# A change to a kernel

A Trainium2 kernel in raw Bass. Each change is traced through the code before it is run; then its result is given, and at the end why.

## The inputs

The reference program's inputs, by name, type and shape:

~~~text
x: float32 [8, 1024, 128]
adj: float32 [8, 1024, 1024]
nodemask: float32 [8, 1024]
L0_gnn_W: float32 [128, 128]
L0_gnn_a: float32 [4, 64]
L1_gnn_W: float32 [128, 128]
L1_gnn_b: float32 [128]
L1_gnn_a1: float32 [128]
L1_gnn_a2: float32 [128]
L1_gnn_att_b: float32 []
L2_gnn_W1: float32 [5, 128, 256]
L2_gnn_b1: float32 [5, 256]
L2_gnn_W2: float32 [5, 256, 128]
L2_gnn_b2: float32 [5, 128]
L2_gnn_fusion_w: float32 [5]
L3_gnn_W_q: float32 [128, 128]
L3_gnn_W_k: float32 [128, 128]
L3_gnn_W_v: float32 [128, 128]
L3_gnn_W_e: float32 [8, 1]
L3_gnn_W_o: float32 [128, 128]
~~~

## The kernel

This version passes the check below. Parts that the changes do not touch are left out, as marked.

~~~python
from contextlib import ExitStack
import concourse.bass as bass
import numpy as np
from concourse import mybir
ALU = mybir.AluOpType
ACT = mybir.ActivationFunctionType
F32 = mybir.dt.float32
BF16 = mybir.dt.bfloat16
AX_X = mybir.AxisListType.X
RMAX = bass.bass_isa.ReduceOp.max
P = 128
B, N, D = 8, 1024, 128
NT = N // P
HALF = 512
H0, D0 = 4, 32
C0 = 64
H3, D3 = 8, 16
C3 = 32
G, GN, DH = 5, 25, 256
GROUPS = [list(range(25)), [0, 1, 2, 3, 4, 5, 6, 7, 8], [0, 9, 10, 11, 12, 13, 14],
          [6, 7, 8, 12, 13, 14], [3, 4, 5, 9, 10, 11]]
SETUP_V = 24
BIG = float(2.0 ** 100)
EPS = 1e-5
TERMS = [(0, 0), (0, 1), (1, 0), (1, 1), (0, 2), (2, 0)]
KQ = D3 * len(TERMS)
SLOTS = 7
A_STAGES = (["load"] + [("adj", t) for t in range(NT)] + ["h0", "h0x", "tall", "tB", "v0"]
            + [s for g in range(2) for s in [("c", g, 0), ("c", g, 1)] + [("p0", g, t) for t in range(NT)]
               + [("o", g), ("y0", g)]]
            + ["mean0", "ln0", "h1", "s1"] + [("att1", t) for t in range(NT)] + ["y1", "mean1", "ln1", "x25", "sup1", "h25",
               "sup2", "o25", "f25", "mean2", "ln2", "negT"])
B_STAGES = (["x3", "x3T", "qk", "rest", "parts", "stack"] + [("max", t, c) for t in range(NT) for c in range(4)]
            + ["shift", "shift row"]
            + [s for g in range(2) for s in [("att", g, t, c) for t in range(NT) for c in range(2)] + [("end", g)]]
            + ["o3", "on", "z", "mean3", "ln3"])
def merged():
    order, a = [], 0
    for n in range(len(B_STAGES)):
        order.append(("B", B_STAGES[n]))
        while a < (len(A_STAGES) - 2) * (n + 1) // len(B_STAGES):
            order.append(("A", A_STAGES[a]))
            a += 1
    return order + [("A", s) for s in A_STAGES[a:]]
ORDER = merged()
def bank_plan():
    keys = [("max", k) for k in range(16 * NT)] + [("shift", 0)] + [("score", k) for k in range(16 * NT)]
    return ({key: 5 + n % 3 for n, key in enumerate(keys)},
            {key: keys[n - 3] if n >= 3 else None for n, key in enumerate(keys)})
BANK, BEFORE = bank_plan()
def build(nc, a):
    with ExitStack() as ctx:
        def sb(name, shape, dt=F32):
            return ctx.enter_context(nc.sbuf_tensor(name, shape, dt))
        def sem(name):
            return ctx.enter_context(nc.semaphore(name))
        ps = ctx.enter_context(nc.psum_tensor("ps", [P, 8, 512], F32))
        def banks(first, count):
            return ps[:, first:first + count, :].rearrange("p b n -> p (b n)")
        ident = sb("ident", [P, P])
# ... lines 61 to 75 left out
        web = sb("web", [P, H3])
# ... lines 77 to 117 left out
        adjb = sb("adjb", [P, 2, HALF])
        neg = sb("neg", [P, 2, N], BF16)
        negT = sb("negT", [P, NT, N], BF16)
        x3 = sb("x3", [P, NT, D])
        qk_all = sb("qk", [P, 2, H3 * N], BF16)
        qk = qk_all[0:KQ + 1].rearrange("p s (h n) -> p s h n", h=H3)
        qs, ks = qk[:, 0], qk[:, 1]
        ring = sb("ring", [P, SLOTS, N])
        flat = ring[:].rearrange("p a n -> p (a n)")
        parts = flat[:, 0:3 * N].bitcast(BF16).rearrange("p (s c n) -> p s c n", s=2, c=3)
        rest = ring[:, 3:5]
        junk = sb("junk", [P, 2, HALF], BF16)
        v3_all = sb("v3", [P, NT * H3 * (D3 + 1) + C3 - D3 - 1])
        v3 = v3_all[:, 0:NT * H3 * (D3 + 1)].rearrange("p (t h c) -> p t h c", t=NT, h=H3)
        mx = sb("mx", [P, 2, H3, NT])
        sh = sb("sh", [P, H3, NT])
        shT = sb("shT", [H3 * NT, P], BF16)
        oz = sb("oz", [P, 2, N])
        x3T, o3n = oz[:, 0], oz[:, 1].rearrange("p (t d) -> p t d", t=NT)
        den3 = sb("den3", [P, NT, H3])
        stat3 = sb("stat3", [P, NT, 6])
        mv3 = sb("mv3", [P, NT, 2])
        sd3 = sb("sd3", [P, NT])
        parts_d = nc.dram_tensor("qk_parts", [2, 3, P, N], BF16).ap()
# ... lines 142 to 148 left out
        PER, HEAD = {}, {}
        def signal(name, per=1, head=0):
            s = sem(name)
            PER[s], HEAD[s] = per, head
            return s
        weights_in = sem("weights_in")
        waits_alone = sem("waits_alone")
        setup_t = sem("setup_t")
        setup_v = sem("setup_v")
# ... lines 158 to 214 left out
        h25_ps = signal("h25_ps")
        h25_ok = signal("h25_ok", 2)
        sup2_ps = signal("sup2_ps")
        sup2_ok = signal("sup2_ok")
        o25_ps = signal("o25_ps")
        o25_ok = signal("o25_ok", G + 2)
        adjb_in = [signal(f"adjb_in_{n}", 16 * NT) for n in range(2)]
        neg_ok = signal("neg_ok", 2 * NT, head=2)
        x3T_ps = signal("x3T_ps")
        x3T_ok = signal("x3T_ok")
        qk_ps = signal("qk_ps", 2)
        v_ps = signal("v_ps")
        v3_ok = signal("v3_ok")
        part1_ok = signal("part1_ok", 2)
        rest_ok = signal("rest_ok", 2)
        part2_ok = signal("part2_ok", 2)
        part3_ok = signal("part3_ok", 2)
        parts_out = signal("parts_out", 32)
        stack_in = [signal(f"stack_in_{g}", 16 * 2 * len(TERMS), head=1) for g in range(2)]
        mxs_ps = signal("mxs_ps", 2 * H3 * NT)
        mx_ok = signal("mx_ok", 2 * H3 * NT, head=1)
        sh_ok = signal("sh_ok", 3)
        shT_ps = signal("shT_ps")
        shT_ok = signal("shT_ok")
        shift_in = signal("shift_in", 16)
        sc_ps = signal("sc_ps", 2 * H3 * NT, head=1)
        p3_ok = signal("p3_ok", 2 * H3 * NT)
        pv3 = signal("pv3", 2 * NT)
        oT3_ok = signal("oT3_ok", 2)
        o3_ps = signal("o3_ps", 2)
        den3_ok = signal("den3_ok", 2)
        on_ok = signal("on_ok", 2)
        onT_ps = signal("onT_ps")
        onT_ok = signal("onT_ok")
# ... lines 249 to 256 left out
        def at(eng, b, s, k):
            if isinstance(b, int):
                return PER[s] * b + k + HEAD[s]
            value = registers[eng]
            eng.reg_mul(value, b[0], PER[s])
            eng.reg_add(value, value, PER[s] * b[1] + k + HEAD[s])
            return value
        def of(array, b):
            return array[b] if isinstance(b, int) else array[b[0] + b[1]]
        x_d = a["x"].rearrange("b (t p) d -> b p t d", p=P)
        out_d = a["out"].rearrange("b (t p) d -> b p t d", p=P)
        names = ["L0_gnn_W", "L1_gnn_W", "L3_gnn_W_q", "L3_gnn_W_k", "L3_gnn_W_v", "L3_gnn_W_o"]
        def tiles(first):
            return banks(first, 2).rearrange("p (t n) -> p t n", t=NT)
        def threes():
            return [(n, ps[:, n, :], 3 * n, min(3, NT - 3 * n)) for n in range(3)]
        def unit(k):
            return k // (8 * NT), k // 8 % NT, k // 2 % 4, k % 2
        def max_unit(k):
            return k // (2 * H3), k // 2 % H3, k % 2
        registers = {eng: ctx.enter_context(eng.register(f"wait_value_{n}"))
                     for n, eng in enumerate([nc.sync, nc.gpsimd, nc.scalar, nc.vector, nc.tensor])}
        block = ctx.enter_context(nc.Block())
        def turns(eng, early, late):
            for _ in early(0):
                pass
            with eng.Fori(0, B - 1) as r:
                work = {"A": early((r, 1)), "B": late((r, 0))}
                coming = {which: next(work[which]) for which in work}
                for which, stage in ORDER:
                    if coming[which] == stage:
                        coming[which] = next(work[which], None)
                assert coming == {"A": None, "B": None}
            for _ in late(B - 1):
                pass
        @block.sync
        def _(sp):
            def load(dst, src, **how):
                sp.dma_start(dst, src, **how).then_inc(weights_in, 16)
            for n, name in enumerate(names):
                load(raw[:, n, :], a[name])
            load(ident[:], a["ident"])
            load(gpair[:], a["gpair"])
            load(grow[:], a["grow"])
            sp.wait_ge(setup_g, 1)
            for h in range(H0):
                for half in range(2):
# ... lines 304 to 316 left out
            for s in (adjT_ps, agr_ok, ln_ok, negT_ok, neg_ok, mx_ok, sc_ps, y3_ok, stored, *stack_in):
                sp.wait_ge(setup_v, SETUP_V).then_inc(s, HEAD[s])
            def early(b):
                yield "load"
                sp.wait_ge(ln_ok, at(sp, b, ln_ok, 0))
                sp.dma_start(xr[:], of(x_d, b)).then_inc(x_in, 16)
                for t in range(NT):
                    yield "adj", t
                    sp.wait_ge(adjT_ps, at(sp, b, adjT_ps, 2 * t - 2))
                    sp.wait_ge(agr_ok, at(sp, b, agr_ok, 1 if t >= 2 else 0))
                    sp.dma_start(adja[:, t % 2], of(a["adj"], b)[t * P:(t + 1) * P]).then_inc(adja_in[t % 2], 16)
            def late(b):
                yield "x3"
                def load_adj(t):
                    for half in range(2):
                        sp.wait_ge(neg_ok, at(sp, b, neg_ok, 2 * t + half - 1))
                        sp.dma_start(adjb[:, half], of(a["adj"], b)[t * P:(t + 1) * P, half * HALF:(half + 1) * HALF])\
                            .then_inc(adjb_in[half], 16)
                load_adj(0)
                yield "qk"
                load_adj(1)
                yield "parts"
                load_adj(2)
                yield "stack"
                for g in range(2):
                    sp.wait_ge(stack_in[g], at(sp, b, stack_in[g], 0))
                for side in range(2):
                    sp.wait_ge(part3_ok, at(sp, b, part3_ok, side + 1))
                    sp.dma_start(parts_d[side].rearrange("c p n -> p c n"), parts[:, side]).then_inc(parts_out, 16)
                sp.wait_ge(parts_out, at(sp, b, parts_out, 32))
                for g in range(2):
                    heads = slice(4 * g, 4 * g + 4)
                    for side in range(2):
                        for t, pair in enumerate(TERMS):
                            sp.dma_start(qk[D3 * t:D3 * t + D3, side, heads, :],
                                         parts_d[side, pair[side]].rearrange("(h d) n -> d h n", h=H3)[:, heads])\
                                .then_inc(stack_in[g], 16)
                for t in range(NT):
                    yield "max", t, 3
                    if t + 3 < NT:
                        load_adj(t + 3)
                yield "shift row"
                sp.wait_ge(shT_ok, at(sp, b, shT_ok, 1))
                sp.dma_start(qs[KQ:KQ + 1].rearrange("o h (t n) -> o (h t) n", n=P), shT[:]).then_inc(shift_in, 16)
                yield "ln3"
                sp.wait_ge(ln3_ok, at(sp, b, ln3_ok, NT))
                sp.dma_start(of(out_d, b), o3n).then_inc(stored, 16)
            turns(sp, early, late)
            sp.wait_ge(stored, at(sp, B, stored, 0))
        W_ALL = 16 * (len(names) + 3 + 2 * H0 + 3 + 1 + 1 + 4 + 2 + 1)
        @block.gpsimd
        def _(pool):
            pool.memset(ablk, 0.0).then_inc(setup_g, 1)
            pool.memset(ones[:], 1.0).then_inc(setup_g, 1)
            pool.memset(v0_all[:], 0.0).then_inc(setup_g, 1)
            pool.memset(v3_all[:], 0.0).then_inc(setup_g, 1)
            pool.memset(epst[:], EPS).then_inc(setup_g, 1)
            pool.memset(hx[:], 1.0).then_inc(setup_g, 1)
            pool.wait_ge(setup_g, 6)
            pool.memset(v3[:, :, :, D3:D3 + 1], 1.0).then_inc(setup_g, 1)
            pool.wait_ge(setup_v, SETUP_V)
            def early(b):
                yield "adj", 0
                pool.wait_ge(adja_in[0], at(pool, b, adja_in[0], 16))
                pool.wait_ge(ln_ok, at(pool, b, ln_ok, 0))
                pool.tensor_tensor(a25[:], adja[0:GN, 0, 0:GN], ident[0:GN, 0:GN], ALU.add).then_inc(agr_ok, 1)
                pool.wait_ge(agr_ok, at(pool, b, agr_ok, 1))
                pool.tensor_tensor(agr[:], a25[:].unsqueeze(1).broadcast_to([GN, G, GN]), gpair[:], ALU.mult)\
                    .then_inc(agr_ok, 1)
                first = b * NT if isinstance(b, int) else (b[0] + b[1]) * NT
                pool.tensor_copy(msk[:], maskall[:, bass.ds(first, NT)]).then_inc(mask_ok, 1)
                yield "tall"
                pool.wait_ge(tmax_ok, at(pool, b, tmax_ok, 1)).then_inc(waits_alone, 1)
                pool.partition_all_reduce(tall[:], tmx[:], P, RMAX).then_inc(tall_ok, 1)
                yield "v0"
                pool.wait_ge(tBE_ok, at(pool, b, tBE_ok, 2))
                pool.wait_ge(h0_ok, at(pool, b, h0_ok, 3))
                pool.tensor_tensor(v0[:, :, :, 0:D0], hx[:, :, 0:D].rearrange("p t (h d) -> p t h d", h=H0),
                                   tB[:].unsqueeze(3).broadcast_to([P, NT, H0, D0]), ALU.mult).then_inc(v0_ok, 1)
                pool.tensor_copy(v0[:, :, :, D0:D0 + 1], tB[:].unsqueeze(3)).then_inc(v0_ok, 1)
                for g in range(2):
                    yield "y0", g
# ... lines 399 to 402 left out
                    pool.tensor_tensor(
                        eh.rearrange("p t (h d) -> p t h d", h=2),
                        emp[:, :, 2 * g:2 * g + 2].unsqueeze(3).broadcast_to([P, NT, 2, D0]),
                        hsum[:, C0 * g:C0 * g + C0].rearrange("p (h d) -> p h d", h=2).unsqueeze(1)
                        .broadcast_to([P, NT, 2, D0]), ALU.mult).then_inc(eh_ok, 1)
            def late(b):
                def mask(t):
                    for half in range(2):
                        pool.wait_ge(adjb_in[half], at(pool, b, adjb_in[half], 16 * (t + 1)))
                        pool.wait_ge(mx_ok, at(pool, b, mx_ok, 2 * H3 * max(t - 1, 0))).then_inc(waits_alone, 1)
                        pool.tensor_scalar(neg[:, t % 2, half * HALF:(half + 1) * HALF], adjb[:, half], -1.0, BIG,
                                           ALU.add, ALU.mult).then_inc(neg_ok, 1)
                yield "x3"
                mask(0)
                yield "qk"
                mask(1)
                yield "parts"
                for side in range(2):
                    pool.wait_ge(part2_ok, at(pool, b, part2_ok, side + 1))
                    pool.tensor_tensor(parts[:, side, 2], rest[:, side], parts[:, side, 1], ALU.subtract)\
                        .then_inc(part3_ok, 1)
                for t in range(NT):
                    yield "max", t, 3
                    if t + 2 < NT:
                        mask(t + 2)
            turns(pool, early, late)
        @block.scalar
        def _(act):
            act.wait_ge(setup_v, 5)
            nc.scalar.activation(gw[:], gw[:], ACT.Exp).then_inc(setup_a, 1)
            act.wait_ge(setup_v, SETUP_V)
            def copy(out, in_, s, scale=1.0):
                nc.scalar.activation(out, in_, ACT.Copy, scale=scale).then_inc(s, 1)
            def early(b):
                def root(layer):
                    act.wait_ge(ln_aggr, at(act, b, ln_aggr, NT * (layer + 1)))
                    nc.scalar.activation(sd[:], mv[:, :, 1], ACT.Sqrt, bias=epst[:, 0:1]).then_inc(ln_root, 1)
# ... lines 440 to 503 left out
            def late(b):
                yield "x3T"
                act.wait_ge(x3T_ps, at(act, b, x3T_ps, 1))
                copy(x3T, banks(3, 2), x3T_ok)
                yield "qk"
                for side, scale in enumerate([0.25, 1.0]):
                    act.wait_ge(qk_ps, at(act, b, qk_ps, side + 1))
                    copy(parts[:, side, 0], banks(5 - 2 * side, 2), part1_ok, scale)
                yield "rest"
                for side in range(2):
                    act.wait_ge(rest_ok, at(act, b, rest_ok, side + 1))
                    copy(parts[:, side, 1], rest[:, side], part2_ok)
                yield "parts"
                act.wait_ge(v_ps, at(act, b, v_ps, 1))
                copy(v3[:, :, :, 0:D3], banks(5, 2).rearrange("p (t h d) -> p t h d", t=NT, h=H3), v3_ok)
                yield "shift"
                act.wait_ge(shT_ps, at(act, b, shT_ps, 1))
                copy(shT[:], banks(BANK["shift", 0], 1)[0:H3 * NT, 0:P], shT_ok)
                for g in range(2):
                    for t in range(NT):
                        for k in range(8 * (NT * g + t), 8 * (NT * g + t + 1)):
                            if k % 4 == 0:
                                yield "att", g, t, k % 8 // 4
                            n, half = k // 2, k % 2
                            act.wait_ge(sc_ps, at(act, b, sc_ps, k + 1))
                            if n >= SLOTS and half == 0:
                                act.wait_ge(pv3, at(act, b, pv3, (n - SLOTS) // 4 + 1))
                            nc.scalar.activation(ring[:, n % SLOTS, half * HALF:(half + 1) * HALF],
                                                 banks(BANK["score", k], 1), ACT.Exp).then_inc(p3_ok, 1)
                    yield "end", g
                    act.wait_ge(pv3, at(act, b, pv3, NT * (g + 1)))
                    if g == 1:
                        act.wait_ge(stored, at(act, b, stored, 0))
                    copy(oz[:, g], banks(3, 2), oT3_ok)
                yield "on"
                act.wait_ge(onT_ps, at(act, b, onT_ps, 1))
                copy(oz[:, 0], banks(3, 2), onT_ok)
                yield "mean3"
                act.wait_ge(ln3_aggr, at(act, b, ln3_aggr, NT))
                nc.scalar.activation(sd3[:], mv3[:, :, 1], ACT.Sqrt, bias=epst[:, 0:1]).then_inc(ln3_root, 1)
            turns(act, early, late)
        @block.vector
        def _(dve):
            steps = [0]
            def step(ins):
                ins.then_inc(setup_v, 1)
                steps[0] += 1
                dve.wait_ge(setup_v, steps[0])
# ... lines 552 to 580 left out
            def early(b):
                def means(layer, src):
                    for t in range(NT):
                        nc.vector.bn_stats(stats[:, t], src[:, t]).then_inc(ln_stats, 1)
                    dve.wait_ge(ln_stats, at(dve, b, ln_stats, NT * (layer + 1))).then_inc(waits_alone, 1)
                    for t in range(NT):
                        nc.vector.bn_aggr(mv[:, t], stats[:, t]).then_inc(ln_aggr, 1)
                def norm(layer, src, out):
                    dve.wait_ge(ln_root, at(dve, b, ln_root, layer + 1))
                    nc.vector.reciprocal(sd[:], sd[:]).then_inc(ln_rec, 1)
                    dve.wait_ge(ln_rec, at(dve, b, ln_rec, layer + 1))
                    for t in range(NT):
                        nc.vector.tensor_scalar(out[:, t], src[:, t], mv[:, t, 0:1], sd[:, t:t + 1],
                                                ALU.subtract, ALU.mult).then_inc(ln_ok, 1)
# ... lines 595 to 705 left out
                dve.wait_ge(y1_ok, at(dve, b, y1_ok, 3))
                nc.vector.tensor_tensor(yr[:], yr[:], xr[:], ALU.add).then_inc(y1_ok, 1)
                dve.wait_ge(y1_ok, at(dve, b, y1_ok, 4))
                means(1, yr)
# ... lines 710 to 713 left out
                nc.vector.tensor_tensor(h25, banks(0, 1)[:, 0:2 * G * GN].rearrange("p (g n) -> p g n", n=GN),
                                        b2a[:].unsqueeze(2).broadcast_to([P, 2 * G, GN]), ALU.add).then_inc(h25_ok, 1)
                dve.wait_ge(h25_ok, at(dve, b, h25_ok, 1))
                nc.vector.tensor_scalar(h25, h25, 0.0, None, ALU.max).then_inc(h25_ok, 1)
                yield "o25"
                dve.wait_ge(o25_ps, at(dve, b, o25_ps, 1))
                for g in range(G):
                    nc.vector.tensor_scalar(o25[:, g], banks(0, 2)[0:GN, g * D:(g + 1) * D], 0.0, gw[:, g:g + 1],
                                            ALU.max, ALU.mult).then_inc(o25_ok, 1)
                dve.wait_ge(o25_ok, at(dve, b, o25_ok, G))
                nc.vector.tensor_reduce(f25[:], o25[:].rearrange("p g d -> p d g"), AX_X, ALU.add).then_inc(o25_ok, 1)
                dve.wait_ge(o25_ok, at(dve, b, o25_ok, G + 1))
                nc.vector.tensor_tensor(xr[0:GN, 0], xr[0:GN, 0], f25[:], ALU.add).then_inc(o25_ok, 1)
                yield "mean2"
                dve.wait_ge(o25_ok, at(dve, b, o25_ok, G + 2))
# ... lines 729 to 731 left out
                norm(2, xr, x3)
                yield "negT"
                dve.wait_ge(sc_ps, at(dve, b, sc_ps, 0))
                nc.vector.tensor_scalar(negT[:], adjT[:], -1.0, BIG, ALU.add, ALU.mult).then_inc(negT_ok, 1)
            def late(b):
                def maximum(k):
                    t, h, half = max_unit(k)
                    dve.wait_ge(mx_ok, at(dve, b, mx_ok, max(k - 1, 0)))
                    dve.wait_ge(mxs_ps, at(dve, b, mxs_ps, k + 1)).then_inc(waits_alone, 1)
                    nc.vector.tensor_tensor_reduce(
                        out=junk[:, k % 2], in0=banks(BANK["max", k], 1), in1=neg[:, t % 2, half * HALF:(half + 1) * HALF],
                        scale=1.0, scalar=-3e38, op0=ALU.add, op1=ALU.max,
                        accum_out=mx[:, half, h, t:t + 1]).then_inc(mx_ok, 1)
                yield "qk"
                for side, scale in enumerate([0.25, 1.0]):
                    dve.wait_ge(part1_ok, at(dve, b, part1_ok, side + 1))
                    nc.vector.scalar_tensor_tensor(out=rest[:, side], in0=banks(5 - 2 * side, 2), scalar=scale,
                                                   in1=parts[:, side, 0], op0=ALU.mult, op1=ALU.subtract)\
                        .then_inc(rest_ok, 1)
                for t in range(NT):
                    for k in range(2 * H3 * t, 2 * H3 * (t + 1)):
                        if k % 4 == 0:
                            yield "max", t, k % 16 // 4
                        if k % 16 == 0:
                            dve.wait_ge(neg_ok, at(dve, b, neg_ok, 2 * t + 2))
                        maximum(k)
                yield "shift"
                wb = web[:].unsqueeze(2).broadcast_to([P, H3, NT])
                dve.wait_ge(mx_ok, at(dve, b, mx_ok, 2 * H3 * NT))
                nc.vector.tensor_tensor(sh[:], mx[:, 0], mx[:, 1], ALU.max).then_inc(sh_ok, 1)
                dve.wait_ge(sh_ok, at(dve, b, sh_ok, 1))
                nc.vector.tensor_tensor(sh[:], sh[:], wb, ALU.add).then_inc(sh_ok, 1)
                dve.wait_ge(sh_ok, at(dve, b, sh_ok, 2))
                nc.vector.tensor_tensor(sh[:], wb, sh[:], ALU.subtract).then_inc(sh_ok, 1)
                yield "o3"
                for g in range(2):
                    O3 = tiles(3 + 2 * g).rearrange("p t (h c) -> p t h c", c=C3)
                    heads = slice(4 * g, 4 * g + 4)
                    dve.wait_ge(o3_ps, at(dve, b, o3_ps, 2))
                    nc.vector.reciprocal(den3[:, :, heads], O3[:, :, :, D3]).then_inc(den3_ok, 1)
                    dve.wait_ge(den3_ok, at(dve, b, den3_ok, g + 1))
                    nc.vector.tensor_tensor(
                        o3n[:, :, C0 * g:C0 * g + C0].rearrange("p t (h d) -> p t h d", h=4), O3[:, :, :, 0:D3],
                        den3[:, :, heads].unsqueeze(3).broadcast_to([P, NT, 4, D3]), ALU.mult).then_inc(on_ok, 1)
                yield "z"
                dve.wait_ge(z_ps, at(dve, b, z_ps, 1))
                nc.vector.tensor_tensor(o3n, tiles(5), x3[:], ALU.add).then_inc(y3_ok, 1)
                yield "mean3"
                dve.wait_ge(y3_ok, at(dve, b, y3_ok, 1))
                for t in range(NT):
                    nc.vector.bn_stats(stat3[:, t], o3n[:, t]).then_inc(ln3_stats, 1)
                dve.wait_ge(ln3_stats, at(dve, b, ln3_stats, NT)).then_inc(waits_alone, 1)
                for t in range(NT):
                    nc.vector.bn_aggr(mv3[:, t], stat3[:, t]).then_inc(ln3_aggr, 1)
                yield "ln3"
                dve.wait_ge(ln3_root, at(dve, b, ln3_root, 1))
                nc.vector.reciprocal(sd3[:], sd3[:]).then_inc(ln3_rec, 1)
                dve.wait_ge(ln3_rec, at(dve, b, ln3_rec, 1))
                for t in range(NT):
                    nc.vector.tensor_scalar(o3n[:, t], o3n[:, t], mv3[:, t, 0:1], sd3[:, t:t + 1],
                                            ALU.subtract, ALU.mult).then_inc(ln3_ok, 1)
            turns(dve, early, late)
        @block.tensor
        def _(pe):
            mm, tr = nc.tensor.matmul, nc.tensor.transpose
            pe.wait_ge(weights_in, W_ALL)
            for n in range(len(names)):
                tr(banks(0, 2)[:, n * P:(n + 1) * P], raw[:, n], ident[:])
            tr(banks(2, 1)[:, 0:B * NT], mrow, ident[0:B * NT, 0:B * NT]).then_inc(setup_t, 1)
            pe.wait_ge(setup_v, 6)
            mm(banks(3, 1)[:, 0:2 * H0], w0t, ablk, start=True, stop=True)
            mm(banks(3, 1)[:, 16:18], raw[:, 1], acol[:, 0:2], start=True, stop=True)
            mm(banks(3, 1)[0:1, 32:34], acol[:, 2:3], acol[:, 0:2], start=True, stop=True).then_inc(setup_t, 1)
            pe.wait_ge(setup_v, SETUP_V)
            pe.wait_ge(setup_g, 7)
            def turn_x(first, x, s):
                for t in range(NT):
                    last = tr(banks(first, 2)[:, t * P:(t + 1) * P], x[:, t], ident[:])
                last.then_inc(s, 1)
            def early(b):
# ... lines 812 to 900 left out
                yield "x25"
                pe.wait_ge(ln_ok, at(pe, b, ln_ok, 2 * NT)).then_inc(waits_alone, 1)
                tr(banks(0, 1)[:, 0:GN], xr[0:GN, 0], ident[0:GN, 0:GN]).then_inc(x25_ps, 1)
                yield "sup1"
                pe.wait_ge(x25_ok, at(pe, b, x25_ok, 1))
# ... lines 906 to 909 left out
                yield "h25"
                pe.wait_ge(sup1_ok, at(pe, b, sup1_ok, 1)).then_inc(waits_alone, 1)
                for n in range(2 * G):
                    last = mm(banks(0, 1)[:, n * GN:(n + 1) * GN], sup1[:, n * P:(n + 1) * P], nT[:, n // 2],
# ... lines 914 to 921 left out
                yield "o25"
                pe.wait_ge(sup2_ok, at(pe, b, sup2_ok, 1)).then_inc(waits_alone, 1)
                for g in range(G):
                    out = banks(0, 2)[0:GN, g * D:(g + 1) * D]
# ... lines 926 to 928 left out
            def late(b):
                yield "x3"
                def free(key):
                    if BEFORE[key]:
                        what, k = BEFORE[key]
                        reader = {"max": mx_ok, "score": p3_ok, "shift": shT_ok}[what]
                        pe.wait_ge(reader, at(pe, b, reader, k + 1))
                    return banks(BANK[key], 1)
                def for_max(k):
                    t, h, half = max_unit(k)
                    mm(free(("max", k)), qs[0:KQ, h, t * P:(t + 1) * P],
                       ks[0:KQ, h, half * HALF:(half + 1) * HALF], start=True, stop=True).then_inc(mxs_ps, 1)
                def scores(k):
                    g, t, q, half = unit(k)
                    out, cols = free(("score", k)), slice(half * HALF, (half + 1) * HALF)
                    mm(out, identb[:], negT[:, t, cols], start=True, stop=False)
                    mm(out, ks[:, 4 * g + q, t * P:(t + 1) * P], qs[:, 4 * g + q, cols], start=False, stop=True)\
                        .then_inc(sc_ps, 1)
                def values(m):
                    g, t = m // NT, m % NT
                    if m == NT:
                        pe.wait_ge(oT3_ok, at(pe, b, oT3_ok, 1))
                    pe.wait_ge(p3_ok, at(pe, b, p3_ok, 8 * (m + 1)))
                    for half in range(2):
                        for q in range(4):
                            first = (H3 * t + 4 * g + q) * (D3 + 1)
                            last = mm(banks(3 + half, 1)[C3 * q:C3 * (q + 1)], v3_all[:, first:first + C3],
                                      ring[:, (4 * m + q) % SLOTS, half * HALF:(half + 1) * HALF],
                                      start=(t == 0), stop=(t == NT - 1))
                    last.then_inc(pv3, 1)
                pe.wait_ge(ln_ok, at(pe, b, ln_ok, 3 * NT))
                turn_x(3, x3, x3T_ps)
                yield "qk"
                pe.wait_ge(x3T_ok, at(pe, b, x3T_ok, 1))
                for side in range(2):
# ... lines 964 to 971 left out
                last.then_inc(v_ps, 1)
                pe.wait_ge(v3_ok, at(pe, b, v3_ok, 1))
                pe.wait_ge(rest_ok, at(pe, b, rest_ok, 2))
                for g in range(2):
                    pe.wait_ge(stack_in[g], at(pe, b, stack_in[g], PER[stack_in[g]]))
                for t in range(NT):
                    for k in range(2 * H3 * t, 2 * H3 * (t + 1)):
                        if k % 4 == 0:
                            yield "max", t, k % 16 // 4
                        for_max(k)
                yield "shift"
                bank = free(("shift", 0))
                pe.wait_ge(sh_ok, at(pe, b, sh_ok, 3)).then_inc(waits_alone, 1)
                tr(bank[0:H3 * NT, 0:P], sh[:].rearrange("p h t -> p (h t)"), ident[:]).then_inc(shT_ps, 1)
                for g in range(2):
                    for t in range(NT):
                        for k in range(8 * (NT * g + t), 8 * (NT * g + t + 1)):
                            if k % 4 == 0:
                                yield "att", g, t, k % 8 // 4
                            if k == 0:
                                pe.wait_ge(shift_in, at(pe, b, shift_in, 16))
                                pe.wait_ge(negT_ok, at(pe, b, negT_ok, 1))
                            scores(k)
                        if t >= 1:
                            values(NT * g + t - 1)
                    yield "end", g
                    values(NT * g + NT - 1)
                yield "o3"
                pe.wait_ge(oT3_ok, at(pe, b, oT3_ok, 2))
                pe.wait_ge(p3_ok, at(pe, b, p3_ok, 16 * NT))
                for g in range(2):
                    for t in range(NT):
                        last = tr(tiles(3 + 2 * g)[:, t], oz[:, g, t * P:(t + 1) * P], ident[:])
# ... lines 1005 to 1015 left out
_INS = ['x', 'adj', 'nodemask', 'L0_gnn_W', 'L0_gnn_a', 'L1_gnn_W', 'L1_gnn_b', 'L1_gnn_a1', 'L1_gnn_a2',
        'L1_gnn_att_b', 'L2_gnn_W1', 'L2_gnn_b1', 'L2_gnn_W2', 'L2_gnn_b2', 'L2_gnn_fusion_w', 'L3_gnn_W_q',
        'L3_gnn_W_k', 'L3_gnn_W_v', 'L3_gnn_W_e', 'L3_gnn_W_o']
def shape_constants():
    pair = np.zeros((GN, G, GN), np.float32)
    row = np.zeros((GN, G), np.float32)
    for g, nodes in enumerate(GROUPS):
        row[nodes, g] = 1.0
        pair[np.ix_(nodes, [g], nodes)] = 1.0
    return {"ident": np.eye(P, dtype=np.float32), "gpair": pair, "grow": row}
def kernel(**inputs):
# ... lines 1027 to 1035 left out
    for name, v in arrays.items():
        aps[name[3:]] = nc.dram_tensor(name, v.shape, mybir.dt.from_np(v.dtype), kind="ExternalInput").ap()
    aps["out"] = nc.dram_tensor("out_nodes", (B, N, D), F32, kind="ExternalOutput").ap()
# ... lines 1039 to 1041 left out
~~~

## The check

Each version is built for the chip and then run in the instruction-level simulator with its race detector on. The run must end, and the outputs must be finite and agree with the reference within bounds. A version can fail by a data race, a semaphore race, a deadlock, NaN or inf, wrong values, a read of memory that it has not written, or a refusal by the build. The simulator fills memory that was never written with NaN and refuses most reads of bytes that still belong to an earlier tile.

## Change 1, to the kernel above

~~~diff
--- before.py
+++ after.py
@@ -30,9 +30,9 @@
                + [("o", g), ("y0", g)]]
             + ["mean0", "ln0", "h1", "s1"] + [("att1", t) for t in range(NT)] + ["y1", "mean1", "ln1", "x25", "sup1", "h25",
                "sup2", "o25", "f25", "mean2", "ln2", "negT"])
-B_STAGES = (["x3", "x3T", "qk", "rest", "parts", "stack"] + [("max", t, c) for t in range(NT) for c in range(4)]
-            + ["shift", "shift row"]
-            + [s for g in range(2) for s in [("att", g, t, c) for t in range(NT) for c in range(2)] + [("end", g)]]
+B_STAGES = (["x3", "x3T", "qk", "rest", "parts", "stack"] + [("max", t, c) for t in range(NT) for c in range(2)]
+            + [s for g in range(2) for s in [("shift", g), ("shift row", g)]
+               + [("att", g, t, c) for t in range(NT) for c in range(2)] + [("end", g)]]
             + ["o3", "on", "z", "mean3", "ln3"])
 def merged():
     order, a = [], 0
@@ -44,7 +44,10 @@
     return order + [("A", s) for s in A_STAGES[a:]]
 ORDER = merged()
 def bank_plan():
-    keys = [("max", k) for k in range(16 * NT)] + [("shift", 0)] + [("score", k) for k in range(16 * NT)]
+    keys = [("max", k) for k in range(8 * NT)] + [("shift", 0)]
+    for k in range(8 * NT):
+        keys += [("score", k), ("max", 8 * NT + k)]
+    keys += [("shift", 1)] + [("score", k) for k in range(8 * NT, 16 * NT)]
     return ({key: 5 + n % 3 for n, key in enumerate(keys)},
             {key: keys[n - 3] if n >= 3 else None for n, key in enumerate(keys)})
 BANK, BEFORE = bank_plan()
@@ -130,8 +133,8 @@
         v3_all = sb("v3", [P, NT * H3 * (D3 + 1) + C3 - D3 - 1])
         v3 = v3_all[:, 0:NT * H3 * (D3 + 1)].rearrange("p (t h c) -> p t h c", t=NT, h=H3)
         mx = sb("mx", [P, 2, H3, NT])
-        sh = sb("sh", [P, H3, NT])
-        shT = sb("shT", [H3 * NT, P], BF16)
+        sh = sb("sh", [P, 2, H3 // 2, NT])
+        shT = sb("shT", [H3 // 2 * NT, 2, P], BF16)
         oz = sb("oz", [P, 2, N])
         x3T, o3n = oz[:, 0], oz[:, 1].rearrange("p (t d) -> p t d", t=NT)
         den3 = sb("den3", [P, NT, H3])
@@ -218,8 +221,8 @@
         sup2_ok = signal("sup2_ok")
         o25_ps = signal("o25_ps")
         o25_ok = signal("o25_ok", G + 2)
-        adjb_in = [signal(f"adjb_in_{n}", 16 * NT) for n in range(2)]
-        neg_ok = signal("neg_ok", 2 * NT, head=2)
+        adjb_in = [signal(f"adjb_in_{n}", 32 * NT) for n in range(2)]
+        neg_ok = signal("neg_ok", 4 * NT, head=2)
         x3T_ps = signal("x3T_ps")
         x3T_ok = signal("x3T_ok")
         qk_ps = signal("qk_ps", 2)
@@ -233,13 +236,13 @@
         stack_in = [signal(f"stack_in_{g}", 16 * 2 * len(TERMS), head=1) for g in range(2)]
         mxs_ps = signal("mxs_ps", 2 * H3 * NT)
         mx_ok = signal("mx_ok", 2 * H3 * NT, head=1)
-        sh_ok = signal("sh_ok", 3)
-        shT_ps = signal("shT_ps")
-        shT_ok = signal("shT_ok")
-        shift_in = signal("shift_in", 16)
+        sh_ok = signal("sh_ok", 6)
+        shT_ps = signal("shT_ps", 2)
+        shT_ok = signal("shT_ok", 2)
+        shift_in = signal("shift_in", 32)
         sc_ps = signal("sc_ps", 2 * H3 * NT, head=1)
         p3_ok = signal("p3_ok", 2 * H3 * NT)
-        pv3 = signal("pv3", 2 * NT)
+        pv3 = signal("pv3", 4 * NT)
         oT3_ok = signal("oT3_ok", 2)
         o3_ps = signal("o3_ps", 2)
         den3_ok = signal("den3_ok", 2)
@@ -272,8 +275,6 @@
             return [(n, ps[:, n, :], 3 * n, min(3, NT - 3 * n)) for n in range(3)]
         def unit(k):
             return k // (8 * NT), k // 8 % NT, k // 2 % 4, k % 2
-        def max_unit(k):
-            return k // (2 * H3), k // 2 % H3, k % 2
         registers = {eng: ctx.enter_context(eng.register(f"wait_value_{n}"))
                      for n, eng in enumerate([nc.sync, nc.gpsimd, nc.scalar, nc.vector, nc.tensor])}
         block = ctx.enter_context(nc.Block())
@@ -327,9 +328,10 @@
                     sp.dma_start(adja[:, t % 2], of(a["adj"], b)[t * P:(t + 1) * P]).then_inc(adja_in[t % 2], 16)
             def late(b):
                 yield "x3"
-                def load_adj(t):
+                def load_adj(m):
+                    t = m % NT
                     for half in range(2):
-                        sp.wait_ge(neg_ok, at(sp, b, neg_ok, 2 * t + half - 1))
+                        sp.wait_ge(neg_ok, at(sp, b, neg_ok, 2 * m + half - 1))
                         sp.dma_start(adjb[:, half], of(a["adj"], b)[t * P:(t + 1) * P, half * HALF:(half + 1) * HALF])\
                             .then_inc(adjb_in[half], 16)
                 load_adj(0)
@@ -352,12 +354,17 @@
                                          parts_d[side, pair[side]].rearrange("(h d) n -> d h n", h=H3)[:, heads])\
                                 .then_inc(stack_in[g], 16)
                 for t in range(NT):
-                    yield "max", t, 3
-                    if t + 3 < NT:
-                        load_adj(t + 3)
-                yield "shift row"
-                sp.wait_ge(shT_ok, at(sp, b, shT_ok, 1))
-                sp.dma_start(qs[KQ:KQ + 1].rearrange("o h (t n) -> o (h t) n", n=P), shT[:]).then_inc(shift_in, 16)
+                    yield "max", t, 1
+                    load_adj(t + 3)
+                for g in range(2):
+                    yield "shift row", g
+                    sp.wait_ge(shT_ok, at(sp, b, shT_ok, g + 1))
+                    sp.dma_start(qs[KQ:KQ + 1, 4 * g:4 * g + 4].rearrange("o h (t n) -> o (h t) n", n=P), shT[:, g])\
+                        .then_inc(shift_in, 16)
+                    for t in range(NT - 3):
+                        if g == 0:
+                            yield "att", 0, t, 1
+                            load_adj(NT + t + 3)
                 yield "ln3"
                 sp.wait_ge(ln3_ok, at(sp, b, ln3_ok, NT))
                 sp.dma_start(of(out_d, b), o3n).then_inc(stored, 16)
@@ -406,11 +413,11 @@
                         hsum[:, C0 * g:C0 * g + C0].rearrange("p (h d) -> p h d", h=2).unsqueeze(1)
                         .broadcast_to([P, NT, 2, D0]), ALU.mult).then_inc(eh_ok, 1)
             def late(b):
-                def mask(t):
+                def mask(m):
                     for half in range(2):
-                        pool.wait_ge(adjb_in[half], at(pool, b, adjb_in[half], 16 * (t + 1)))
-                        pool.wait_ge(mx_ok, at(pool, b, mx_ok, 2 * H3 * max(t - 1, 0))).then_inc(waits_alone, 1)
-                        pool.tensor_scalar(neg[:, t % 2, half * HALF:(half + 1) * HALF], adjb[:, half], -1.0, BIG,
+                        pool.wait_ge(adjb_in[half], at(pool, b, adjb_in[half], 16 * (m + 1)))
+                        pool.wait_ge(mx_ok, at(pool, b, mx_ok, 8 * max(m - 1, 0))).then_inc(waits_alone, 1)
+                        pool.tensor_scalar(neg[:, m % 2, half * HALF:(half + 1) * HALF], adjb[:, half], -1.0, BIG,
                                            ALU.add, ALU.mult).then_inc(neg_ok, 1)
                 yield "x3"
                 mask(0)
@@ -422,9 +429,11 @@
                     pool.tensor_tensor(parts[:, side, 2], rest[:, side], parts[:, side, 1], ALU.subtract)\
                         .then_inc(part3_ok, 1)
                 for t in range(NT):
-                    yield "max", t, 3
-                    if t + 2 < NT:
-                        mask(t + 2)
+                    yield "max", t, 1
+                    mask(t + 2)
+                for t in range(NT - 2):
+                    yield "att", 0, t, 1
+                    mask(NT + t + 2)
             turns(pool, early, late)
         @block.scalar
         def _(act):
@@ -516,10 +525,10 @@
                 yield "parts"
                 act.wait_ge(v_ps, at(act, b, v_ps, 1))
                 copy(v3[:, :, :, 0:D3], banks(5, 2).rearrange("p (t h d) -> p t h d", t=NT, h=H3), v3_ok)
-                yield "shift"
-                act.wait_ge(shT_ps, at(act, b, shT_ps, 1))
-                copy(shT[:], banks(BANK["shift", 0], 1)[0:H3 * NT, 0:P], shT_ok)
-                for g in range(2):
+                for g in range(2):
+                    yield "shift", g
+                    act.wait_ge(shT_ps, at(act, b, shT_ps, g + 1))
+                    copy(shT[:, g], banks(BANK["shift", g], 1)[0:H3 // 2 * NT, 0:P], shT_ok)
                     for t in range(NT):
                         for k in range(8 * (NT * g + t), 8 * (NT * g + t + 1)):
                             if k % 4 == 0:
@@ -527,11 +536,11 @@
                             n, half = k // 2, k % 2
                             act.wait_ge(sc_ps, at(act, b, sc_ps, k + 1))
                             if n >= SLOTS and half == 0:
-                                act.wait_ge(pv3, at(act, b, pv3, (n - SLOTS) // 4 + 1))
+                                act.wait_ge(pv3, at(act, b, pv3, 2 * ((n - SLOTS) // 4 + 1)))
                             nc.scalar.activation(ring[:, n % SLOTS, half * HALF:(half + 1) * HALF],
                                                  banks(BANK["score", k], 1), ACT.Exp).then_inc(p3_ok, 1)
                     yield "end", g
-                    act.wait_ge(pv3, at(act, b, pv3, NT * (g + 1)))
+                    act.wait_ge(pv3, at(act, b, pv3, 2 * NT * (g + 1)))
                     if g == 1:
                         act.wait_ge(stored, at(act, b, stored, 0))
                     copy(oz[:, g], banks(3, 2), oT3_ok)
@@ -735,13 +744,24 @@
                 nc.vector.tensor_scalar(negT[:], adjT[:], -1.0, BIG, ALU.add, ALU.mult).then_inc(negT_ok, 1)
             def late(b):
                 def maximum(k):
-                    t, h, half = max_unit(k)
+                    g, t, q, half = unit(k)
+                    if k % 8 == 0:
+                        dve.wait_ge(neg_ok, at(dve, b, neg_ok, 2 * (k // 8) + 2))
                     dve.wait_ge(mx_ok, at(dve, b, mx_ok, max(k - 1, 0)))
                     dve.wait_ge(mxs_ps, at(dve, b, mxs_ps, k + 1)).then_inc(waits_alone, 1)
                     nc.vector.tensor_tensor_reduce(
                         out=junk[:, k % 2], in0=banks(BANK["max", k], 1), in1=neg[:, t % 2, half * HALF:(half + 1) * HALF],
                         scale=1.0, scalar=-3e38, op0=ALU.add, op1=ALU.max,
-                        accum_out=mx[:, half, h, t:t + 1]).then_inc(mx_ok, 1)
+                        accum_out=mx[:, half, 4 * g + q, t:t + 1]).then_inc(mx_ok, 1)
+                def shift(g):
+                    heads = slice(4 * g, 4 * g + 4)
+                    wb = web[:, heads].unsqueeze(2).broadcast_to([P, 4, NT])
+                    dve.wait_ge(mx_ok, at(dve, b, mx_ok, 8 * NT * (g + 1)))
+                    nc.vector.tensor_tensor(sh[:, g], mx[:, 0, heads], mx[:, 1, heads], ALU.max).then_inc(sh_ok, 1)
+                    dve.wait_ge(sh_ok, at(dve, b, sh_ok, 3 * g + 1))
+                    nc.vector.tensor_tensor(sh[:, g], sh[:, g], wb, ALU.add).then_inc(sh_ok, 1)
+                    dve.wait_ge(sh_ok, at(dve, b, sh_ok, 3 * g + 2))
+                    nc.vector.tensor_tensor(sh[:, g], wb, sh[:, g], ALU.subtract).then_inc(sh_ok, 1)
                 yield "qk"
                 for side, scale in enumerate([0.25, 1.0]):
                     dve.wait_ge(part1_ok, at(dve, b, part1_ok, side + 1))
@@ -749,20 +769,19 @@
                                                    in1=parts[:, side, 0], op0=ALU.mult, op1=ALU.subtract)\
                         .then_inc(rest_ok, 1)
                 for t in range(NT):
-                    for k in range(2 * H3 * t, 2 * H3 * (t + 1)):
-                        if k % 4 == 0:
-                            yield "max", t, k % 16 // 4
-                        if k % 16 == 0:
-                            dve.wait_ge(neg_ok, at(dve, b, neg_ok, 2 * t + 2))
-                        maximum(k)
-                yield "shift"
-                wb = web[:].unsqueeze(2).broadcast_to([P, H3, NT])
-                dve.wait_ge(mx_ok, at(dve, b, mx_ok, 2 * H3 * NT))
-                nc.vector.tensor_tensor(sh[:], mx[:, 0], mx[:, 1], ALU.max).then_inc(sh_ok, 1)
-                dve.wait_ge(sh_ok, at(dve, b, sh_ok, 1))
-                nc.vector.tensor_tensor(sh[:], sh[:], wb, ALU.add).then_inc(sh_ok, 1)
-                dve.wait_ge(sh_ok, at(dve, b, sh_ok, 2))
-                nc.vector.tensor_tensor(sh[:], wb, sh[:], ALU.subtract).then_inc(sh_ok, 1)
+                    for c in range(2):
+                        yield "max", t, c
+                        for k in range(8 * t + 4 * c, 8 * t + 4 * c + 4):
+                            maximum(k)
+                yield "shift", 0
+                shift(0)
+                for t in range(NT):
+                    for c in range(2):
+                        yield "att", 0, t, c
+                        for k in range(8 * (NT + t) + 4 * c, 8 * (NT + t) + 4 * c + 4):
+                            maximum(k)
+                yield "shift", 1
+                shift(1)
                 yield "o3"
                 for g in range(2):
                     O3 = tiles(3 + 2 * g).rearrange("p t (h c) -> p t h c", c=C3)
@@ -935,26 +954,25 @@
                         pe.wait_ge(reader, at(pe, b, reader, k + 1))
                     return banks(BANK[key], 1)
                 def for_max(k):
-                    t, h, half = max_unit(k)
-                    mm(free(("max", k)), qs[0:KQ, h, t * P:(t + 1) * P],
-                       ks[0:KQ, h, half * HALF:(half + 1) * HALF], start=True, stop=True).then_inc(mxs_ps, 1)
+                    g, t, q, half = unit(k)
+                    mm(free(("max", k)), qs[0:KQ, 4 * g + q, t * P:(t + 1) * P],
+                       ks[0:KQ, 4 * g + q, half * HALF:(half + 1) * HALF], start=True, stop=True).then_inc(mxs_ps, 1)
                 def scores(k):
                     g, t, q, half = unit(k)
                     out, cols = free(("score", k)), slice(half * HALF, (half + 1) * HALF)
                     mm(out, identb[:], negT[:, t, cols], start=True, stop=False)
                     mm(out, ks[:, 4 * g + q, t * P:(t + 1) * P], qs[:, 4 * g + q, cols], start=False, stop=True)\
                         .then_inc(sc_ps, 1)
-                def values(m):
+                def values(m, half):
                     g, t = m // NT, m % NT
                     if m == NT:
                         pe.wait_ge(oT3_ok, at(pe, b, oT3_ok, 1))
                     pe.wait_ge(p3_ok, at(pe, b, p3_ok, 8 * (m + 1)))
-                    for half in range(2):
-                        for q in range(4):
-                            first = (H3 * t + 4 * g + q) * (D3 + 1)
-                            last = mm(banks(3 + half, 1)[C3 * q:C3 * (q + 1)], v3_all[:, first:first + C3],
-                                      ring[:, (4 * m + q) % SLOTS, half * HALF:(half + 1) * HALF],
-                                      start=(t == 0), stop=(t == NT - 1))
+                    for q in range(4):
+                        first = (H3 * t + 4 * g + q) * (D3 + 1)
+                        last = mm(banks(3 + half, 1)[C3 * q:C3 * (q + 1)], v3_all[:, first:first + C3],
+                                  ring[:, (4 * m + q) % SLOTS, half * HALF:(half + 1) * HALF],
+                                  start=(t == 0), stop=(t == NT - 1))
                     last.then_inc(pv3, 1)
                 pe.wait_ge(ln_ok, at(pe, b, ln_ok, 3 * NT))
                 turn_x(3, x3, x3T_ps)
@@ -975,27 +993,31 @@
                 for g in range(2):
                     pe.wait_ge(stack_in[g], at(pe, b, stack_in[g], PER[stack_in[g]]))
                 for t in range(NT):
-                    for k in range(2 * H3 * t, 2 * H3 * (t + 1)):
-                        if k % 4 == 0:
-                            yield "max", t, k % 16 // 4
-                        for_max(k)
-                yield "shift"
-                bank = free(("shift", 0))
-                pe.wait_ge(sh_ok, at(pe, b, sh_ok, 3)).then_inc(waits_alone, 1)
-                tr(bank[0:H3 * NT, 0:P], sh[:].rearrange("p h t -> p (h t)"), ident[:]).then_inc(shT_ps, 1)
-                for g in range(2):
+                    for c in range(2):
+                        yield "max", t, c
+                        for k in range(8 * t + 4 * c, 8 * t + 4 * c + 4):
+                            for_max(k)
+                for g in range(2):
+                    yield "shift", g
+                    bank = free(("shift", g))
+                    pe.wait_ge(sh_ok, at(pe, b, sh_ok, 3 * g + 3)).then_inc(waits_alone, 1)
+                    tr(bank[0:H3 // 2 * NT, 0:P], sh[:, g].rearrange("p h t -> p (h t)"), ident[:]).then_inc(shT_ps, 1)
                     for t in range(NT):
                         for k in range(8 * (NT * g + t), 8 * (NT * g + t + 1)):
                             if k % 4 == 0:
                                 yield "att", g, t, k % 8 // 4
+                            if k % (8 * NT) == 0:
+                                pe.wait_ge(shift_in, at(pe, b, shift_in, 16 * (g + 1)))
                             if k == 0:
-                                pe.wait_ge(shift_in, at(pe, b, shift_in, 16))
                                 pe.wait_ge(negT_ok, at(pe, b, negT_ok, 1))
                             scores(k)
-                        if t >= 1:
-                            values(NT * g + t - 1)
+                            if g == 0:
+                                for_max(8 * NT + k)
+                            if t >= 1 and k % 8 in (2, 4):
+                                values(NT * g + t - 1, k % 8 // 4)
                     yield "end", g
-                    values(NT * g + NT - 1)
+                    values(NT * g + NT - 1, 0)
+                    values(NT * g + NT - 1, 1)
                 yield "o3"
                 pe.wait_ge(oT3_ok, at(pe, b, oT3_ok, 2))
                 pe.wait_ge(p3_ok, at(pe, b, p3_ok, 16 * NT))
~~~

### Trace

1. The diff in order.
   - `B_STAGES`: "max" has two chunks per tile instead of four. Each g gets its own "shift"/"shift row" before its "att" stages.
   - `bank_plan`: max 0–63, shift 0, then score k alternating with max 64+k, then shift 1 and scores 64–127, over banks 5–7.
   - `sh` becomes [P,2,4,8] and `shT` becomes [32,2,128].
   - `PER` changes: `adjb_in` 256, `neg_ok` 32, `sh_ok` 6, `shT_ps` and `shT_ok` 2, `shift_in` 32, `pv3` 32.
   - `max_unit` is removed.
   - Sync: `load_adj(m)` for m 0–15, and two shift-row DMAs.
   - Pool: `mask(m)` for m 0–15.
   - ACT: shift copy per g, and doubled `pv3` counts.
   - Vector: `maximum` in g-major order, `shift(g)`, and late maxima inside att 0.
   - Tensor: `for_max` by `unit`, `values(m, half)`, and interleaving in att 0.

2. Do all engines yield in the order of `ORDER`?
   - Sync: max t 1 (t 0–7), shift row 0, att 0 t 1 (t 0–4), shift row 1, ln3.
   - Pool: max t 1, then att 0 t 1 (t 0–5).
   - ACT: shift 0, att 0, end 0, shift 1, att 1, end 1.
   - Vector: max t c, shift 0, att 0 t c, shift 1, o3.
   - Tensor: max, shift 0, att 0, end 0, shift 1, att 1, end 1, o3.
   - Each is a subsequence of `B_STAGES`, so `assert coming == {"A": None, "B": None}` holds for the printed part.

3. Bank plan against Tensor's issue order. Tensor runs `scores(k)` then `for_max(8 * NT + k)`, which is the key order; `values` touches only banks 3 and 4.
   - Predecessors: score 0 follows max 62, max 64 follows max 63, score 1 follows shift 0, max 65 follows score 0.
   - In the middle, score k follows max 64+k-2 and max 64+k follows score k-1.
   - At the end, shift 1 follows max 126, score 64 follows score 63, score 65 follows max 127, score 66 follows shift 1.
   - `free` waits `k + 1` on the reader of that key: `mx_ok`, `p3_ok`, or `shT_ok`, with g+1 for shift g. Vector, ACT and Tensor therefore hold three different banks, which meets the Trainium skill's PSUM page rule that two engines must not be on one bank and quadrant at once.
   - At the o3 stage, `p3_ok` 128 covers the last scores, and max 127 was read before shift 1.

4. The mask pipeline. Does a slot of `neg` get overwritten early?
   - `mask(m)` writes slot m%2 after `mx_ok` 8*max(m-1,0). For m=2 that is 8, so unit 0 is read; for m=9 it is 64; for m=15 it is 112, so unit 13 is read.
   - `maximum(k)` reads `neg[:, t % 2]`. NT is 8, so t%2 equals (k//8)%2.
   - It waits `neg_ok` 2*(k//8)+2. For k=120 that is 32, which is both halves of mask 15.
   - For m=0 and 1 the wait is 128b plus head 1, so the previous batch has been read. No early overwrite.

5. `adjb` has a single buffer per half. `load_adj(m)` waits 2m+half-1 plus head 2.
   - Mask m-1 of the same half makes the count 2(m-1)+half+1 = 2m+half-1.
   - For m=0, half=0 in batch b, -1 means 32b-1, which is mask 15 half 0 of the previous batch.
   - Loads run 0,1,2; 3–10 in the max stages; 11–15 in att 0. That is 16 loads × 16 = 256 = `PER`.
   - Pool makes 2 + 8 + 6 = 16 masks × 2 halves = 32 = `PER`.
   - The next load waits for the mask, which waits `adjb_in` 16*(m+1), so two DMAs on one semaphore are never in flight together. That is the hazard named on the Trainium skill's DMA page.

6. Can the stages deadlock? Each wait must reach an earlier stage, or the same stage without a cycle.
   - `mask(10)` sits in att 0 0 1 and waits `mx_ok` 72, the maxima of att 0 0 0/1. Those need `neg_ok` for m=8, from max 6 1.
   - `maximum(80)` in att 0 2 0 needs mask 10, from att 0 0 1.
   - Sync's `load_adj(11)` in att 0 0 1 waits for mask 10 in that stage; mask 10 needs load 10, from max 7 1.
   - Nothing on Vector in a stage waits for that stage's own mask. No cycle.

7. Score, exp, values and the ring of 7 slots.
   - `values(t-1, 0)` issues after k%8==2 and `values(t-1, 1)` after k%8==4, each adding one to `pv3`, so unit m ends at 2(m+1). ACT waits exactly that in `2 * ((n - SLOTS) // 4 + 1)`.
   - At tile t, n=4t to 4t+2 need unit t-2. n=4t+3 needs unit t-1, at score 8t+6.
   - Tensor reaches the second half at 8t+4; before it, max 64+8t+4 needs only score 8t+3, which is n=4t+1.
   - First reuse: n=7 reuses slot 0, (7-7)//4 = 0, count 2. Last: n=63 waits (56)//4 = 14, count 30, from `values(14, …)` in tile 7 of g=1.
   - No cycle, and no slot is rewritten before both halves have read it.

8. PSUM accumulation of `values`. `start=(t == 0)` applies per half-bank and per 32-partition quadrant q. Matmuls slipped between them write banks 5–7, or banks 0–2 in the A stages, and `first_mm` clears only the written bank's quadrants, as the PSUM page says. `values(8, 0)` waits `oT3_ok` 1; ACT's copy waits `pv3` 16, which needs both halves of unit 7.

9. Shift rows.
   - `shift(0)` waits `mx_ok` 64, after which heads 0–3 are complete, since `accum_out=mx[:, half, 4 * g + q, t:t + 1]` runs in g-major order. `shift(1)` waits 128.
   - Counts 1, 2 and 4, 5 order the Vector chain; Tensor waits 3 and 6.
   - The transpose takes [128,32] into [32,128]; ACT copies the same extent to `shT[:, g]`.
   - The DMA destination is [1,32,128] with rows (h t), matching the column order of `sh[:, g]`, so the values land as before.
   - Do the late `for_max` reads collide with the shift row DMA? `qs[0:KQ, …]` stops at partition 95; the DMA writes partition 96. Scores for heads 0–3 wait `shift_in` 16, and heads 4–7 wait 32.
   - The second DMA needs `shT_ok` 2, which Tensor enables only after passing 16, so no foreign increment meets that wait.

10. Buffers across batches.
   - The next batch's stack DMAs on `qk` wait `part3_ok`, which follows the new `qk_ps`, behind all late `for_max` in Tensor's in-order matmuls.
   - Ring slots 0–4 (`parts`, `rest`) are rewritten behind the same `qk_ps`.
   - `junk[k % 2]` is guarded by `mx_ok` k-1.
   - `sh` and `shT` of the next batch follow that batch's `mxs_ps` and `shT_ps`, behind the old reads.

11. Legality and space. New operands keep engine, dtype and start partition, and Pool still uses SBUF only. `shT` grows by 256 bytes per partition; the total cannot be formed from the printed lines. Changed positions of A stages against B stages touch partly unseen `early` code (banks 0–2, other buffers); nothing printed there depends on a B stage's position, and `ln2` and `negT` stay after all of B. `negT` still waits for all scores of the old batch.

12. Weighing. No printed line gives a fault. The riskiest new access is Tensor's write of max 64+k between scores in a bank just read by ACT. It is closed by `pe.wait_ge(reader, at(pe, b, reader, k + 1))`, with the predecessor three keys back in true issue order. Remaining doubt lies in left-out lines of `early` and `late`. The forecast is a pass.

Verdict before the run: it passes the check (chance of passing: 88 in 100).

### Result

The version passed the check.

## Why change 1 passed

A near version deadlocked:

~~~text
DeadlockException: Deadlock detected!
simulate(): machine quiescent with 8 timeline(s) still parked — deadlock:
  Core 0: ACT waits for PE, PE waits for ACT.
  The program has branches, so an instruction said to be still to come may never run.
  Core 0: ACT is stuck at I-1280 (Activation, kernel.py:540): pv3 (Sem191) is 0 and must be >= 1. PE I-5670 (Matmult, kernel.py:974) would add 1, but comes 9 instructions after I-5659, where PE is stuck; 31 more instructions would add to it.
[cut]
~~~

From that version to this one (the hunks that bear on the fault; one other is left out):

~~~diff
--- before.py
+++ after.py
@@ -537,9 +537,9 @@
                             act.wait_ge(sc_ps, at(act, b, sc_ps, k + 1))
                             if n >= SLOTS and half == 0:
-                                act.wait_ge(pv3, at(act, b, pv3, (n - SLOTS) // 4 + 1))
+                                act.wait_ge(pv3, at(act, b, pv3, 2 * ((n - SLOTS) // 4 + 1)))
                             nc.scalar.activation(ring[:, n % SLOTS, half * HALF:(half + 1) * HALF],
                                                  banks(BANK["score", k], 1), ACT.Exp).then_inc(p3_ok, 1)
                     yield "end", g
-                    act.wait_ge(pv3, at(act, b, pv3, NT * (g + 1)))
+                    act.wait_ge(pv3, at(act, b, pv3, 2 * NT * (g + 1)))
                     if g == 1:
                         act.wait_ge(stored, at(act, b, stored, 0))
@@ -964,15 +964,14 @@
                     mm(out, ks[:, 4 * g + q, t * P:(t + 1) * P], qs[:, 4 * g + q, cols], start=False, stop=True)\
                         .then_inc(sc_ps, 1)
-                def values(m):
+                def values(m, half):
                     g, t = m // NT, m % NT
                     if m == NT:
                         pe.wait_ge(oT3_ok, at(pe, b, oT3_ok, 1))
                     pe.wait_ge(p3_ok, at(pe, b, p3_ok, 8 * (m + 1)))
-                    for half in range(2):
-                        for q in range(4):
-                            first = (H3 * t + 4 * g + q) * (D3 + 1)
-                            last = mm(banks(3 + half, 1)[C3 * q:C3 * (q + 1)], v3_all[:, first:first + C3],
-                                      ring[:, (4 * m + q) % SLOTS, half * HALF:(half + 1) * HALF],
-                                      start=(t == 0), stop=(t == NT - 1))
+                    for q in range(4):
+                        first = (H3 * t + 4 * g + q) * (D3 + 1)
+                        last = mm(banks(3 + half, 1)[C3 * q:C3 * (q + 1)], v3_all[:, first:first + C3],
+                                  ring[:, (4 * m + q) % SLOTS, half * HALF:(half + 1) * HALF],
+                                  start=(t == 0), stop=(t == NT - 1))
                     last.then_inc(pv3, 1)
                 pe.wait_ge(ln_ok, at(pe, b, ln_ok, 3 * NT))
@@ -1015,8 +1014,9 @@
                             if g == 0:
                                 for_max(8 * NT + k)
-                        if t >= 1:
-                            values(NT * g + t - 1)
+                            if t >= 1 and k % 8 in (2, 4):
+                                values(NT * g + t - 1, k % 8 // 4)
                     yield "end", g
-                    values(NT * g + NT - 1)
+                    values(NT * g + NT - 1, 0)
+                    values(NT * g + NT - 1, 1)
                 yield "o3"
                 pe.wait_ge(oT3_ok, at(pe, b, oT3_ok, 2))
~~~

The place most easily broken is the ring of 7 slots in att 0. At n=7 (k=14) ACT waits for unit 0 of `values` before it reuses slot 0. Tensor must therefore reach those matmuls without needing score 14 read.

In the interleaved key order, `max` 64+k comes three keys after score k-1, so `free` makes max 79 wait for `p3_ok` 15, the exp of score 14. The near version called `values(NT * g + t - 1)` only after all eight k of the tile, behind max 79. ACT then waits for `pv3` and Tensor waits for ACT. The message shows ACT's `pv3` at 0, needing 1, and the adding Matmult 9 instructions past where PE is stuck. That the stuck wait belongs to max 79 is likely; the message does not name it.

Here `if t >= 1 and k % 8 in (2, 4):` issues both halves by k=12, after max 76, which needs only score 11 (n=5). The doubled count `2 * ((n - SLOTS) // 4 + 1)` keeps ACT waiting for both halves.

In the kernel before the change score 15 waited only for score 12, so the late call was safe. The deciding rule is the code's own: each engine takes its waits in program order, and the two waits must not close a cycle.

The trace in hindsight. Step 7 decided the case. It placed the gated slot at score 8t+6 and Tensor's second half at 8t+4, and noted that max 64+8t+4 needs only score 8t+3; recounted for t=1, these are 14, 12, and max 76 after score 11. Step 3's predecessor rule, score k-1 before max 64+k, supplies the edge that deadlocks the near version.

Step 10 leans on `qk_ps` increments that are partly left out, and step 11 on unseen `early` code and an SBUF total that cannot be formed. The pass settles these doubts for the simulator and the build only; a chip was not run.

To carry over. When new work is interleaved into a rotating bank plan, recompute each key's predecessor and check that the matmuls freeing a ring slot are issued before any bank wait on the reader that is itself waiting for that slot.
